# A change to a kernel

A Trainium2 kernel in raw Bass. Each change is traced through the code before it is run; then its result is given, and at the end why.

## The inputs

From the reference program:

~~~python
kernel_name = 'mk_sandwich_d1_jaxref_r8_9905da'
_drawn_inputs = setup_inputs
def setup_inputs(seed: int=0):
    np.random.seed(seed)
    _w = jnp.asarray
    def _L0_attn_setup():
        import jax, jax.numpy as jnp
        import numpy as np
        B, N, D = (8, 256, 128)
        key = jax.random.key(seed)
        k1, k2, k3, k4 = jax.random.split(key, 4)
        data = jax.random.normal(k1, (B, N, D), dtype=jnp.float32)
        W1 = jax.random.normal(k2, (1, D), dtype=jnp.float32) * 0.02
        b1 = jnp.zeros((D,), dtype=jnp.float32)
        W2 = jax.random.normal(k3, (2 * D, D), dtype=jnp.float32) * 0.02
        return {'data': data, 'W1': W1, 'b1': b1, 'W2': W2}
    _L0_attn_in = _L0_attn_setup()
    def _L0_ffn_setup():
        import jax, jax.numpy as jnp
        import numpy as np
        D_IN, D_HID = (128, 512)
        def _ternary(key, shape):
            return jax.random.randint(key, shape, -1, 2).astype(jnp.float32)
        def _tlin(x, w, s):
            return jnp.einsum('bsi,oi->bso', x, w) * s
        key = jax.random.key(seed)
        ks = jax.random.split(key, 12)
        inv = lambda fan: 1.0 / np.sqrt(fan).astype(np.float32)
        return {'x': jax.random.normal(ks[0], (4, 256, D_IN), dtype=jnp.float32), 'w1_w': _ternary(ks[1], (D_HID, D_IN)), 'w1_s': jax.random.uniform(ks[2], (D_HID,), dtype=jnp.float32) * inv(D_IN), 'w2_w': _ternary(ks[3], (D_HID, D_IN)), 'w2_s': jax.random.uniform(ks[4], (D_HID,), dtype=jnp.float32) * inv(D_IN), 'h1_w': _ternary(ks[5], (D_HID, D_HID)), 'h1_s': jax.random.uniform(ks[6], (D_HID,), dtype=jnp.float32) * inv(D_HID), 'h2_w': _ternary(ks[7], (D_HID, D_HID)), 'h2_s': jax.random.uniform(ks[8], (D_HID,), dtype=jnp.float32) * inv(D_HID), 'w3_w': _ternary(ks[9], (D_IN, D_HID)), 'w3_s': jax.random.uniform(ks[10], (D_IN,), dtype=jnp.float32) * inv(D_HID)}
    _L0_ffn_in = _L0_ffn_setup()
    _d = {'L0_attn_data': _L0_attn_in['data'], 'L0_attn_W1': _L0_attn_in['W1'], 'L0_attn_b1': _L0_attn_in['b1'], 'L0_attn_W2': _L0_attn_in['W2'], 'L0_ffn_w1_w': _L0_ffn_in['w1_w'], 'L0_ffn_w1_s': _L0_ffn_in['w1_s'], 'L0_ffn_w2_w': _L0_ffn_in['w2_w'], 'L0_ffn_w2_s': _L0_ffn_in['w2_s'], 'L0_ffn_h1_w': _L0_ffn_in['h1_w'], 'L0_ffn_h1_s': _L0_ffn_in['h1_s'], 'L0_ffn_h2_w': _L0_ffn_in['h2_w'], 'L0_ffn_h2_s': _L0_ffn_in['h2_s'], 'L0_ffn_w3_w': _L0_ffn_in['w3_w'], 'L0_ffn_w3_s': _L0_ffn_in['w3_s']}
    _x0 = _d['L0_attn_data']
    _d['L0_attn_data'] = jax.random.normal(jax.random.fold_in(jax.random.key(seed), 1), (2, 1024, 128), dtype=_x0.dtype)
    del _x0
    return _d
def setup_inputs(seed=0):
    import zlib
    import numpy as np
    out = dict(_drawn_inputs(seed))
    spreads = {'L0_attn_b1': (0.0, 0.269)}
    factors = {}
    for name, (base, spread) in spreads.items():
        noise = np.random.default_rng([zlib.crc32(name.encode()), seed]).standard_normal(out[name].shape)
        drawn = base * np.exp(spread * noise) if base else spread * noise
        out[name] = jnp.asarray(drawn.astype(out[name].dtype))
    for name, factor in factors.items():
        out[name] = (out[name] * factor).astype(out[name].dtype)
    return out
~~~

## The kernel

This version passes the check below. Parts that the changes do not touch are left out, as marked.

~~~python
from contextlib import ExitStack
import concourse.bass as bass
from concourse import mybir
ALU = mybir.AluOpType
ACT = mybir.ActivationFunctionType
AX = mybir.AxisListType
F32 = mybir.dt.float32
F16 = mybir.dt.float16
I32 = mybir.dt.int32
U16 = mybir.dt.uint16
P = 128
EPS = 1e-5
MIN_SQ = 1e-12
N_SCALE = 256.0
W_SCALE = 64.0
LO_SCALE = 2048.0
WARM_UP = 16
A_SCALE = 4096.0
GT = 4
GW = GT * P
def build(nc, data, identity, cols, attn_w, up_w, h1_w, h2_w, w3_w, s3_row, out):
    D = data.shape[1]
    HID = w3_w.shape[0]
    assert D == P
    M = HID // P
    G = data.shape[0] // GW
    BG = 2
    B = G // BG
    BT = BG * GT
    BW = BG * GW
    NR = BG * GT
    UP_TURNS = BG * M
    NS = 2 * HID // 512 + 2 * M + M * D // 512
    x_dram = data.rearrange("(g p t) d -> g p t d", p=P, t=GT)
    out_dram = out.rearrange("(g p t) d -> g p t d", p=P, t=GT)
    with ExitStack() as ctx:
        def sb(name, shape, dt=F32):
            return ctx.enter_context(nc.sbuf_tensor(name, shape, dt))
        def sem(name):
            return ctx.enter_context(nc.semaphore(name))
# ... lines 41 to 69 left out
        root3 = sb("root3", [P, GT // 2])
        gq = sb("gq", [P, G, GT])
        base = sb("base", [P, 3, G, GT])
        rstd = sb("rstd", [P, 3, G, GT])
# ... lines 74 to 82 left out
        z_pos = sb("z_pos", [P, 2, GW])
        sp = sb("sp", [P, 2, GW])
        sp_hi = sb("sp_hi", [P, 2, GW], F16)
        sp_lo = sb("sp_lo", [P, 2, GW], F16)
        y = sb("y", [P, 2, GT, D])
        y2 = sb("y2", [P, 2, GT, D])
        a_hi = sb("a_hi", [P, G, GW], F16)
        a_lo = sb("a_lo", [P, G, GW], F16)
        silu_f = sb("silu_f", [P, 4, GW])
        gelu_f = sb("gelu_f", [P, 4, GW])
        ho_hi = sb("ho_hi", [P, BG, M, GW], F16)
        ho_lo = sb("ho_lo", [P, BG, M, GW], F16)
        he_hi = sb("he_hi", [P, BG, M, GW], F16)
        he_lo = sb("he_lo", [P, BG, M, GW], F16)
        sink = sb("sink", [P, 2 * G * M + M])
        ps_row = ctx.enter_context(nc.psum_tensor("ps_row", [P, 2, 512], F32))
        ps_two = ctx.enter_context(nc.psum_tensor("ps_two", [P, 2, 512], F32))
        ps_up = ctx.enter_context(nc.psum_tensor("ps_up", [P, 4, 512], F32))
        x_in = [sem(f"x_in{g}") for g in range(G)]
        x0_rest_in = sem("x0_rest_in")
        ident_in, cols_in, aw_in, s3_in, up_in, h1_in, h2_in, w3_in = (
            sem(n) for n in ("ident_in", "cols_in", "aw_in", "s3_in", "up_in", "h1_in", "h2_in", "w3_in"))
        ones_set = sem("ones_set")
        warm_set = sem("warm_set")
        pool_step = sem("pool_step")
        vec_step = sem("vec_step")
        z_abs_ready = sem("z_abs_ready")
        z_exp_ready = sem("z_exp_ready")
        rstd_ready = [None] + [sem(f"rstd_ready{n}") for n in (1, 2, 3)]
        centred3 = sem("centred3")
        base_ready = [sem(f"base_ready{n}") for n in range(4)]
        root_ready = sem("root_ready")
        root3_ready = sem("root3_ready")
# ... lines 116 to 153 left out
        up_ready = sem("up_ready")
        silu_done = sem("silu_done")
        gate_done = sem("gate_done")
        up_hi_ready = sem("up_hi_ready")
        up_lo_ready = sem("up_lo_ready")
        hid_ready = sem("hid_ready")
        gelu_done = sem("gelu_done")
        hid_hi_ready = sem("hid_hi_ready")
        hid_lo_ready = sem("hid_lo_ready")
        down_ready = sem("down_ready")
        down_read = sem("down_read")
        half_ready = sem("half_ready")
        out_stored = sem("out_stored")
        off_up = 0
        off_hid = [2 * HID, 2 * HID + M * HID]
        off_w3 = 2 * HID + 2 * M * HID
        blocks = [(off_up, off_hid[0], up_in), (off_hid[0], off_hid[1], h1_in),
                  (off_hid[1], off_w3, h2_in), (off_w3, off_w3 + M * D, w3_in)]
        parts = [(c, min(1024, c1 - c)) for c0, c1, _ in blocks for c in range(c0, c1, 1024)]
        act_high = [(c, loaded) for c0, c1, loaded in blocks[:2] for c in range(c0, c1, 1024)]
        vec_high = [i for i, (c, _) in enumerate(parts) if c >= off_hid[1]]
        def scaled(c):
            return c - 2 * HID
        def half_cols(h):
            return slice(0, GW) if h is None else slice(h * GW // 2, (h + 1) * GW // 2)
        def tiles(h):
            return range(GT) if h is None else range(h * GT // 2, (h + 1) * GT // 2)
        turns = []
        last_downs = []
        for b in range(B):
            last = (b + 1) * BG - 1
            for layer in range(2):
                for g in range(b * BG, last + 1):
                    halves = (0, 1) if layer == 1 and g == G - 1 else (None,)
                    for h in halves:
                        for m in range(M):
                            if layer == 1 and g == last and m == 2:
                                if b == B - 1:
                                    last_downs.append(("down", last, 0) if h == 1 else ("down", last - 1, None))
                                else:
                                    turns.append(("down", last - 1, None))
                            turns.append(("hidden", layer, g, m, h))
            (turns if b < B - 1 else last_downs).append(("down", last, None if b < B - 1 else 1))
        hids = [turn[1:] for turn in turns if turn[0] == "hidden"]
        downs = [turn[1:] for turn in turns + last_downs if turn[0] == "down"]
        def hid_index(layer, g, m, h=None):
            return hids.index((layer, g, m, h))
        def down_bank(g, h=None):
            if g < G - BG:
                return ps_two[:, turns.index(("down", g, h)) % 2]
            return ps_row[:, last_downs.index(("down", g, h)) % 2]
        def turn_read(turn):
            kind, *what = turns[turn]
            if kind == "down":
                return down_read, downs.index(tuple(what)) + 1
            return gelu_done, hids.index(tuple(what)) + 1
        def gate_tile(n):
            return gate_f[:, n % 4]
        def row_bank(g):
            return ps_two[:, g] if g < BG else ps_row[:, g % BG]
        def row_tiles(g):
            return row_bank(g).rearrange("p (t d) -> p t d", t=GT)
        def n_bank(g):
            return ps_two[:, g % BG]
        def up_bank(m, j):
            return ps_up[:, 2 * ((m + 1) % 2) + j]
        block = ctx.enter_context(nc.Block())
        @block.sync
        def _(sync):
            sync.dma_start(x[:, 0, 0:GT // 2], x_dram[0][:, 0:GT // 2]).then_inc(x_in[0], 16)
            sync.dma_start(x[:, 1], x_dram[1]).then_inc(x_in[1], 16)
            sync.dma_start(ident[:], identity).then_inc(ident_in, 16)
            sync.dma_start(x[:, 2], x_dram[2]).then_inc(x_in[2], 16)
            sync.dma_start(x[:, 3], x_dram[3]).then_inc(x_in[3], 16)
            sync.dma_start(aw[:].rearrange("p (k n) -> p k n", k=2), attn_w).then_inc(aw_in, 16)
            sync.dma_start(col[:], cols).then_inc(cols_in, 16)
            sync.dma_start(wf[:, 0:off_hid[0]], up_w).then_inc(up_in, 16)
            for off, w, s in ((off_hid[0], h1_w, h1_in), (off_hid[1], h2_w, h2_in)):
                sync.dma_start(wf[:, off:off + M * HID].rearrange("p (k n) -> p k n", k=M),
                               w.rearrange("(k p) n -> p k n", p=P)).then_inc(s, 16)
            sync.dma_start(wf[:, off_w3:off_w3 + M * D].rearrange("p (k n) -> p k n", k=M),
                           w3_w.rearrange("(k p) n -> p k n", p=P)).then_inc(w3_in, 16)
            sync.dma_start(s3b[:], s3_row.partition_broadcast(P)).then_inc(s3_in, 16)
            for g in range(BG):
                sync.wait_ge(half_ready, 2 * (g + 1))
                sync.dma_start(out_dram[g], x1[:, g]).then_inc(out_stored, 16)
            for g in range(BG, G):
                for half in range(2):
                    sync.wait_ge(half_ready, 2 * g + half + 1)
                    t = slice(half * GT // 2, (half + 1) * GT // 2)
                    sync.dma_start(out_dram[g][:, t], x1[:, g, t]).then_inc(out_stored, 16)
            sync.wait_ge(out_stored, 16 * (BG + 2 * (G - BG)))
        @block.gpsimd
        def _(pool):
            steps = [0]
            def step(ins):
                steps[0] += 1
                ins.then_inc(pool_step, 1)
                return steps[0]
            def row_length(g):
                pool.wait_ge(pow0_ready, g + 1)
                s = step(nc.gpsimd.tensor_tensor(gq[:, g], pow0[:, g, 0:GT], pow0[:, g, GT:2 * GT], ALU.mult))
                pool.wait_ge(pool_step, s)
                nc.gpsimd.tensor_tensor(gq[:, g], gq[:, g], base0[:, g, 0:GT], ALU.mult).then_inc(gq_ready, 1)
            def rstd_pow(n, g, h=None):
                pool.wait_ge(base_ready[n], g + 1)
                t = slice(tiles(h)[0], tiles(h)[-1] + 1)
                nc.gpsimd.tensor_tensor(rstd[:, n - 1, g, t], base[:, n - 1, g, t], neg_half[:, t],
                                        ALU.pow).then_inc(rstd_ready[n], 1)
            def normalise(n, g, src, dst, r, ts, done):
                s = step(nc.gpsimd.tensor_scalar(neg_mean[:, n, g], mv[:, n, g, :, 0], -1.0, 0.0,
                                                 ALU.mult, ALU.add))
                pool.wait_ge(pool_step, s)
                for t in ts:
                    ins = nc.gpsimd.tensor_scalar(dst[:, t], src[:, t], neg_mean[:, n, g, t:t + 1], r[:, t:t + 1],
                                                  ALU.add, ALU.mult)
                ins.then_inc(done, 1)
            def n_rows(g):
                pool.wait_ge(pow0_ready, g + 1)
                normalise(0, g, x[:, g], nrm[:, g], pow0[:, g, 0:GT], range(GT), n_rows_pool)
            def shift(g):
                pool.wait_ge(base_ready[2], g + 1)
                s = step(nc.gpsimd.tensor_scalar(neg_mean[:, 2, g], mv[:, 2, g, :, 0], -1.0, 0.0,
                                                 ALU.mult, ALU.add))
                pool.wait_ge(rstd_ready[2], g + 1)
                pool.wait_ge(pool_step, s)
                nc.gpsimd.tensor_tensor(shift2[:, g], neg_mean[:, 2, g], rstd[:, 1, g],
                                        ALU.mult).then_inc(shift2_ready, 1)
            nc.gpsimd.memset(warm[:], 0.0).then_inc(warm_set, 1)
            nc.gpsimd.memset(ones[:], 1.0).then_inc(ones_set, 1)
            pool.wait_ge(pool_step, step(nc.gpsimd.memset(neg_half[:], -0.5)))
            n_rows(2)
            n_rows(3)
            row_length(0)
            row_length(1)
            row_length(2)
            row_length(3)
            rstd_pow(1, 0)
            rstd_pow(2, 0)
            rstd_pow(1, 1)
            rstd_pow(2, 1)
            rstd_pow(1, 2)
            rstd_pow(1, 3)
            rstd_pow(2, 2)
            shift(2)
            rstd_pow(2, 3)
            shift(3)
            rstd_pow(3, 0)
            rstd_pow(3, 1)
            rstd_pow(3, 2)
            rstd_pow(3, 3, 0)
        @block.scalar
        def _(act):
            def root(g):
                act.wait_ge(base_ready[0], g + 1)
                nc.scalar.activation(root0[:, g], base0[:, g], ACT.Sqrt).then_inc(root_ready, 1)
            def last_root(h):
                act.wait_ge(base_ready[3], G + h)
                t = slice(tiles(h)[0], tiles(h)[-1] + 1)
                nc.scalar.activation(root3[:], base[:, 2, G - 1, t], ACT.Sqrt).then_inc(root3_ready, 1)
            def n_rows(g, ts):
                act.wait_ge(shift0_ready, 1)
                for t in ts:
                    ins = nc.scalar.activation(nrm[:, g, t], x[:, g, t], ACT.Identity, bias=shift0[:, t:t + 1],
                                               scale=pow0[:, g, t:t + 1])
                ins.then_inc(n_rows_act, 1)
            def n_high(g):
                act.wait_ge(nT_ready, g + 1)
                nc.scalar.copy(n_hi[:, g * GW:(g + 1) * GW], n_bank(g)).then_inc(n_hi_ready, 1)
            def relu_sums(b, rs):
                for i in rs:
                    n = b * NR + i
                    act.wait_ge(sim_ready, n + 1)
                    if n >= 2:
                        act.wait_ge(relu_done, n - 1)
                    pair = ps_up[:, 2 * (n % 2):2 * (n % 2) + 2].rearrange("p a n -> p (a n)")
                    nc.scalar.activation(relu_sink[:, n % 2], pair, ACT.Relu,
                                         accum_out=rows[:, b, i:i + 1]).then_inc(relu_done, 1)
            def attn_weights_high():
                act.wait_ge(aw_c_ready, 1)
                nc.scalar.copy(aw_hi[:], aw_c[:]).then_inc(aw_hi_ready, 1)
            def weights_high(i):
                c, loaded = act_high[i]
                act.wait_ge(loaded, 16)
                nc.scalar.activation(w_hi[:, c:c + 1024], wf[:, c:c + 1024], ACT.Copy,
                                     scale=W_SCALE).then_inc(w_hi_act, 1)
            def weights_scaled(i):
                c, loaded = act_high[i]
                act.wait_ge(loaded, 16)
                nc.scalar.activation(w_his[:, scaled(c):scaled(c) + 1024], wf[:, c:c + 1024], ACT.Copy,
                                     scale=W_SCALE / LO_SCALE).then_inc(w_his_act, 1)
            def norm2(g):
                act.wait_ge(shift2_ready, g - BG + 1)
                for t in range(GT):
                    ins = nc.scalar.activation(nrm[:, g, t], x1[:, g, t], ACT.Identity, bias=shift2[:, g, t:t + 1],
                                               scale=rstd[:, 1, g, t:t + 1])
                ins.then_inc(norm2_act, 1)
            def z_size(g):
                act.wait_ge(count_ready, g + 1)
                act.wait_ge(colk_ready, 1)
                if g >= 2:
                    act.wait_ge(sp_ready, g - 1)
                w1c, b1c = colk[:, 4 * M:4 * M + 1], col[:, 4 * M + 1:4 * M + 2]
                nc.scalar.activation(z_abs[:, g % 2], ps_row[:, g % 2], ACT.Abs, bias=b1c,
                                     scale=w1c).then_inc(z_abs_ready, 1)
            def z_positive(g):
                act.wait_ge(z_abs_ready, g + 1)
                w1c, b1c = colk[:, 4 * M:4 * M + 1], col[:, 4 * M + 1:4 * M + 2]
                nc.scalar.activation(z_pos[:, g % 2], ps_row[:, g % 2], ACT.Relu, bias=b1c,
                                     scale=w1c).then_inc(z_read, 1)
            def softplus_exp(g):
                z = z_abs[:, g % 2]
                act.wait_ge(z_abs_ready, g + 1)
                nc.scalar.activation(z, z, ACT.Exp, scale=-1.0).then_inc(z_exp_ready, 1)
            def softplus_ln(g):
                z = z_abs[:, g % 2]
                act.wait_ge(z_exp_ready, g + 1)
                nc.scalar.activation(z, z, ACT.Ln, bias=1.0).then_inc(softplus_log, 1)
            def a_high(g):
                act.wait_ge(aT_ready, g + 1)
                nc.scalar.activation(a_hi[:, g], row_bank(g), ACT.Copy, scale=A_SCALE).then_inc(a_hi_ready, 1)
            def silu(g, ms):
                for m in ms:
# ... lines 377 to 380 left out
                    if g < BG:
                        nc.scalar.activation(silu_f[:, n % 4], up_bank(m, 0), ACT.Silu,
                                             scale=colk[:, m:m + 1]).then_inc(silu_done, 1)
                    else:
                        nc.scalar.activation(silu_f[:, n % 4], up_bank(m, 0), ACT.Tanh,
                                             scale=colk[:, 4 * M + 1 + m:4 * M + 2 + m]).then_inc(silu_done, 1)
            def up_hi(g, m):
                n = M * g + m
                act.wait_ge(gate_done, n + 1)
                if g >= BG:
                    act.wait_ge(down_ready, g - BG + 1)
                nc.scalar.activation(ho_hi[:, g % BG, m], gate_tile(n), ACT.Copy,
                                     scale=1.0 / LO_SCALE).then_inc(up_hi_ready, 1)
            def gelu(layer, g, ms=range(M), h=None):
                dst = (he_hi, ho_hi)[layer]
                scale = colk[:, (2 + layer) * M:(3 + layer) * M]
                for m in ms:
                    n = hid_index(layer, g, m, h)
                    src = ps_two[:, turns.index(("hidden", layer, g, m, h)) % 2, half_cols(h)]
                    act.wait_ge(hid_ready, n + 1)
                    nc.scalar.activation(dst[:, g % BG, m, half_cols(h)], src, ACT.Gelu,
                                         scale=scale[:, m:m + 1]).then_inc(hid_hi_ready, 1)
                    if n >= 4:
                        act.wait_ge(hid_lo_ready, n - 3)
                    nc.scalar.activation(gelu_f[:, n % 4, half_cols(h)], src, ACT.Gelu,
                                         scale=scale[:, m:m + 1]).then_inc(gelu_done, 1)
            nc.scalar.dma_start(x[:, 0, GT // 2:GT], x_dram[0][:, GT // 2:GT]).then_inc(x0_rest_in, 16)
            root(0)
            n_rows(0, [0, 1])
            root(1)
            n_rows(0, [2, 3])
# ... lines 412 to 520 left out
            gelu(1, 2, [3])
            gelu(1, 3, [0], 0)
            gelu(1, 3, [1], 0)
            gelu(1, 3, [2], 0)
            gelu(1, 3, [3], 0)
            gelu(1, 3, [0], 1)
            gelu(1, 3, [1], 1)
            gelu(1, 3, [2], 1)
            gelu(1, 3, [3], 1)
            last_root(1)
        @block.tensor
        def _(pe):
            def n_transpose(g):
                if g == 0:
                    pe.wait_ge(ident_in, 16)
                if g == 0:
                    pe.wait_ge(n_rows_act, 2)
                elif g < BG:
                    pe.wait_ge(n_rows_vec, g)
                else:
                    pe.wait_ge(n_rows_pool, g - 1)
                    pe.wait_ge(n_lo_ready, g - 1)
                for t in range(GT):
                    mm = nc.tensor.transpose(n_bank(g)[:, t * P:(t + 1) * P], nrm[:, g, t], ident[:])
                mm.then_inc(nT_ready, 1)
# ... lines 546 to 558 left out
            def similarity(b, rs):
                for i in rs:
                    sim_half(b, i, 0)
                    sim_half(b, i, 1)
            def counter(g):
# ... lines 564 to 573 left out
                mm.then_inc(count_ready, 1)
            def row_product(dst, hi, lo, w, first):
                for t in range(GT):
                    o = dst[:, t * P:(t + 1) * P]
# ... lines 578 to 584 left out
            def attn_data(g):
                if g == 0:
                    pe.wait_ge(aw_lo_ready, 1)
                pe.wait_ge(n_lo_ready, g + 1)
                if g < BG:
                    pe.wait_ge(n_lo_ready, g + 3)
                else:
                    pe.wait_ge(z_read, g + 1)
                c = slice(g * GW, (g + 1) * GW)
                row_product(row_bank(g), n_hi[:, c], n_lo[:, c], slice(0, D), True).then_inc(pa_ready, 1)
            def attn_counter(g):
                pe.wait_ge(sp_hi_ready, g + 1)
                pe.wait_ge(sp_lo_ready, g + 1)
                pe.wait_ge(data_scaled, g + 1)
                row_product(row_bank(g), sp_hi[:, g % 2], sp_lo[:, g % 2],
                            slice(D, 2 * D), False).then_inc(pb_ready, 1)
            def a_transpose(g):
                if g < BG:
                    pe.wait_ge(norm2_vec, g + 1)
                else:
                    pe.wait_ge(norm2_act, g - BG + 1)
                for t in range(GT):
                    mm = nc.tensor.transpose(row_bank(g)[:, t * P:(t + 1) * P], nrm[:, g, t], ident[:])
                mm.then_inc(aT_ready, 1)
            def product(dst, w_col, w_for_lo, hi, lo, first, last, general):
                w = slice(w_col, w_col + P)
                nc.tensor.matmul(dst, w_hi[:, w], hi, start=first, stop=False)
                if general:
                    nc.tensor.matmul(dst, w_lo[:, w], hi, start=False, stop=False)
                return nc.tensor.matmul(dst, w_for_lo, lo, start=False, stop=last)
            def low_parts(general, off):
                if general:
                    pe.wait_ge(w_lo_ready, sum(c < off for c, _ in parts))
            def up(g, general, ms=range(M)):
# ... lines 619 to 622 left out
                for m in ms:
# ... lines 624 to 628 left out
                    for j in range(2):
                        c = off_up + j * HID + m * P
                        product(up_bank(m, j), c, w_hi[:, c:c + P], a_hi[:, g], a_lo[:, g],
                                True, True, general).then_inc(up_ready, 1)
            def hidden(layer, g, general, ms=range(M), h=None):
                src_hi, src_lo = ((ho_hi, ho_lo), (he_hi, he_lo))[layer]
                low_parts(general, off_hid[layer] + M * HID)
                if layer == 0:
                    pe.wait_ge(w_hi_act, len(act_high))
                    pe.wait_ge(w_his_act, len(act_high) - 1)
                else:
                    pe.wait_ge(w_his_vec, len(vec_high) - 1)
                for m in ms:
                    turn = turns.index(("hidden", layer, g, m, h))
                    if turn >= 2:
                        pe.wait_ge(*turn_read(turn - 2))
                    else:
                        pe.wait_ge(a_lo_ready, turn + 1)
                    for k in range(M):
                        if m == 0 and layer == 0:
                            pe.wait_ge(up_hi_ready, M * g + k + 1)
                            pe.wait_ge(up_lo_ready, M * g + k + 1)
                        elif m == 0:
                            pe.wait_ge(hid_hi_ready, hid_index(0, g, k) + 1)
                            pe.wait_ge(hid_lo_ready, hid_index(0, g, k) + 1)
                        c = off_hid[layer] + k * HID + m * P
                        mm = product(ps_two[:, turn % 2, half_cols(h)], c, w_his[:, scaled(c):scaled(c) + P],
                                     src_hi[:, g % BG, k, half_cols(h)], src_lo[:, g % BG, k, half_cols(h)], k == 0,
                                     k == M - 1, general)
                    mm.then_inc(hid_ready, 1)
            def down(g, general, h=None):
                low_parts(general, off_w3 + M * D)
                pe.wait_ge(w_his_vec, len(vec_high))
                if g < G - BG:
                    pe.wait_ge(*turn_read(turns.index(("down", g, h)) - 2))
                elif last_downs.index(("down", g, h)) < 2:
                    pe.wait_ge(a_lo_ready, G)
                else:
                    pe.wait_ge(down_read, BG + last_downs.index(("down", g, h)) - 1)
                for k in range(M):
                    pe.wait_ge(hid_hi_ready, hid_index(1, g, k, h) + 1)
                    pe.wait_ge(hid_lo_ready, hid_index(1, g, k, h) + 1)
                    w = slice(off_w3 + k * D, off_w3 + (k + 1) * D)
                    ws = slice(scaled(w.start), scaled(w.stop))
                    for t in tiles(h):
                        o = down_bank(g, h)[:, t * P:(t + 1) * P]
                        c = slice(t * P, (t + 1) * P)
                        hi, lo = ho_hi[:, g % BG, k, c], ho_lo[:, g % BG, k, c]
                        nc.tensor.matmul(o, hi, w_hi[:, w], start=(k == 0 and t == tiles(h)[0]), stop=False)
                        if general:
                            nc.tensor.matmul(o, hi, w_lo[:, w], start=False, stop=False)
                        mm = nc.tensor.matmul(o, lo, w_his[:, ws], start=False,
                                              stop=(k == M - 1 and t == tiles(h)[-1]))
                mm.then_inc(down_ready, 1)
            def flag_total():
                pe.wait_ge(lo_any_ready, 1)
                pe.wait_ge(ones_set, 1)
                nc.tensor.matmul(ps_row[0:1, 1, 0:2], lo_any[:, 0:1], ones[:, 0:2], start=True,
                                 stop=True).then_inc(lo_all_ready, 1)
            def flag_value():
                pe.wait_ge(flag_ready, 1)
                return pe.value_load(flag[0:1, 0:1].bitcast(I32), min_val=0, max_val=2**31 - 1)
            def ffn(general):
# ... lines 692 to 745 left out
                hidden(1, 3, general, [0], 0)
                down(2, general)
                hidden(1, 3, general, [1], 0)
                hidden(1, 3, general, [2], 0)
                hidden(1, 3, general, [3], 0)
                hidden(1, 3, general, [0], 1)
                hidden(1, 3, general, [1], 1)
                down(3, general, 0)
                hidden(1, 3, general, [2], 1)
                hidden(1, 3, general, [3], 1)
                down(3, general, 1)
            def keep_busy(n):
                for _ in range(n):
                    nc.tensor.matmul(ps_row[:, 1], warm[:, 0:P], warm[:], start=True, stop=True)
            pe.wait_ge(warm_set, 1)
            keep_busy(WARM_UP)
            n_transpose(0)
            n_transpose(1)
            sim_half(0, 0, 0)
            sim_half(0, 0, 1)
            sim_half(0, 1, 0)
# ... lines 767 to 797 left out
        def _(dve):
            steps = [0]
            def step(ins):
                steps[0] += 1
                ins.then_inc(vec_step, 1)
                return steps[0]
            def moments(n, g, src, ts=range(GT)):
                for t in ts:
                    s = step(nc.vector.bn_stats(stats[:, n, g % 2, t], src[:, t]))
                for t in ts:
                    dve.wait_ge(vec_step, s - ts[-1] + t)
                    e = step(nc.vector.bn_aggr(mv[:, n, g, t], stats[:, n, g % 2, t]))
                dve.wait_ge(vec_step, e)
            def moments_plus(n, g, src, eps, ts=range(GT)):
                moments(n, g, src, ts)
                t = slice(ts[0], ts[-1] + 1)
                nc.vector.tensor_scalar(base[:, n - 1, g, t], mv[:, n, g, t, 1], eps, None,
                                        ALU.add).then_inc(base_ready[n], 1)
            stats_step = {}
            def ln0_stats(g):
                dve.wait_ge(x_in[g], 16)
                for t in range(GT):
                    if g == 0 and t == GT // 2:
                        dve.wait_ge(x0_rest_in, 16)
                    stats_step[g] = step(nc.vector.bn_stats(stats[:, 0, g % 2, t], x[:, g, t]))
            def ln0(g):
                for t in range(GT):
                    dve.wait_ge(vec_step, stats_step[g] - (GT - 1) + t)
                    e = step(nc.vector.bn_aggr(mv[:, 0, g, t], stats[:, 0, g % 2, t]))
                dve.wait_ge(vec_step, e)
                var = mv[:, 0, g, :, 1]
                k = 1.0 / (N_SCALE * N_SCALE)
                step(nc.vector.tensor_scalar(small[:, g], var, EPS, MIN_SQ * k, ALU.add, ALU.mult))
                s = step(nc.vector.tensor_scalar(base0[:, g, GT:2 * GT], var, EPS, None, ALU.add))
                dve.wait_ge(vec_step, s)
                nc.vector.scalar_tensor_tensor(out=base0[:, g, 0:GT], in0=var, scalar=D * k, in1=small[:, g],
                                               op0=ALU.mult, op1=ALU.max).then_inc(base_ready[0], 1)
            def inverse_root(g):
                dve.wait_ge(root_ready, g + 1)
                nc.vector.reciprocal(pow0[:, g], root0[:, g]).then_inc(pow0_ready, 1)
                if g == 0:
                    dve.wait_ge(pow0_ready, 1)
                    nc.vector.scalar_tensor_tensor(out=shift0[:], in0=mv[:, 0, 0, :, 0], scalar=-1.0,
                                                   in1=pow0[:, 0, 0:GT], op0=ALU.mult,
                                                   op1=ALU.mult).then_inc(shift0_ready, 1)
            def n_rows(g):
                dve.wait_ge(pow0_ready, g + 1)
                for t in range(GT):
                    ins = nc.vector.tensor_scalar(nrm[:, g, t], x[:, g, t], mv[:, 0, g, t, 0:1],
                                                  pow0[:, g, t:t + 1], ALU.subtract, ALU.mult)
                ins.then_inc(n_rows_vec, 1)
            def n_low(g):
                dve.wait_ge(n_hi_ready, g + 1)
                c = slice(g * GW, (g + 1) * GW)
                nc.vector.tensor_tensor(n_lo[:, c], n_bank(g), n_hi[:, c], ALU.subtract).then_inc(n_lo_ready, 1)
            def softplus_sum(g):
                dve.wait_ge(softplus_log, g + 1)
                dve.wait_ge(z_read, g + 1)
                if g >= 2:
                    dve.wait_ge(sp_lo_ready, g - 1)
                nc.vector.tensor_tensor(sp[:, g % 2], z_abs[:, g % 2], z_pos[:, g % 2], ALU.add).then_inc(sp_ready, 1)
            def softplus_hi(g):
                dve.wait_ge(sp_ready, g + 1)
                if g >= 2:
                    dve.wait_ge(pb_ready, g - 1)
                nc.vector.tensor_copy(sp_hi[:, g % 2], sp[:, g % 2]).then_inc(sp_hi_ready, 1)
            def softplus_low(g):
                dve.wait_ge(sp_hi_ready, g + 1)
                nc.vector.tensor_tensor(sp_lo[:, g % 2], sp[:, g % 2], sp_hi[:, g % 2],
                                        ALU.subtract).then_inc(sp_lo_ready, 1)
            def scale_data(g):
                dve.wait_ge(pa_ready, g + 1)
                dve.wait_ge(gq_ready, g + 1)
                nc.vector.tensor_tensor(row_tiles(g), row_tiles(g),
                                        gq[:, g].unsqueeze(2).to_broadcast([P, GT, D]), ALU.mult).then_inc(data_scaled, 1)
            def attn_moments(g):
                dve.wait_ge(pb_ready, g + 1)
                moments_plus(1, g, row_tiles(g), EPS * W_SCALE * W_SCALE)
            def centre3(g, ts):
                t = slice(ts[0], ts[-1] + 1)
                nc.vector.tensor_tensor(y2[:, g % 2, t], y[:, g % 2, t],
                                        mv[:, 3, g, t, 0].unsqueeze(2).to_broadcast([P, len(ts), D]),
                                        ALU.subtract).then_inc(centred3, 1)
            def residual(g):
                dve.wait_ge(rstd_ready[1], g + 1)
                for t in range(GT):
                    s = step(nc.vector.scalar_tensor_tensor(out=x1[:, g, t], in0=row_tiles(g)[:, t],
                                                            scalar=rstd[:, 0, g, t:t + 1], in1=x[:, g, t],
                                                            op0=ALU.mult, op1=ALU.add))
                dve.wait_ge(vec_step, s)
            def moments2(g):
                moments_plus(2, g, x1[:, g], EPS)
            def norm2(g):
                dve.wait_ge(rstd_ready[2], g + 1)
                for t in range(GT):
                    ins = nc.vector.tensor_scalar(nrm[:, g, t], x1[:, g, t], mv[:, 2, g, t, 0:1],
                                                  rstd[:, 1, g, t:t + 1], ALU.subtract, ALU.mult)
                ins.then_inc(norm2_vec, 1)
            def scaled_low(dst, src, hi, n):
                return nc.vector.tensor_tensor_reduce(dst, src, hi, LO_SCALE, 0.0, ALU.subtract, ALU.max,
                                                      sink[:, n:n + 1])
            def a_low(g):
                dve.wait_ge(a_hi_ready, g + 1)
                nc.vector.scalar_tensor_tensor(out=a_lo[:, g], in0=row_bank(g), scalar=A_SCALE, in1=a_hi[:, g],
                                               op0=ALU.mult, op1=ALU.subtract).then_inc(a_lo_ready, 1)
            def gate(g, m):
# ... lines 904 to 910 left out
                if g >= BG:
                    dve.wait_ge(vec_step, step(nc.vector.scalar_tensor_tensor(
                        out=silu_f[:, n % 4], in0=silu_f[:, n % 4], scalar=1.0, in1=up_bank(m, 0), op0=ALU.add,
                        op1=ALU.mult)))
# ... lines 915 to 917 left out
            def gate_low(g, m):
                n = M * g + m
                dve.wait_ge(up_hi_ready, n + 1)
                nc.vector.scalar_tensor_tensor(out=ho_lo[:, g % BG, m], in0=ho_hi[:, g % BG, m],
                                               scalar=-LO_SCALE, in1=gate_tile(n), op0=ALU.mult,
                                               op1=ALU.add).then_inc(up_lo_ready, 1)
            def hid_low(layer, g, ms=range(M), h=None):
                src, dst = ((he_hi, he_lo), (ho_hi, ho_lo))[layer]
                for m in ms:
                    n = hid_index(layer, g, m, h)
                    dve.wait_ge(gelu_done, n + 1)
                    scaled_low(dst[:, g % BG, m, half_cols(h)], gelu_f[:, n % 4, half_cols(h)], src[:, g % BG, m, half_cols(h)], n).then_inc(hid_lo_ready, 1)
            def ffn_out(g, h=None):
                dve.wait_ge(down_ready, downs.index((g, h)) + 1)
                if g == 0:
                    dve.wait_ge(s3_in, 16)
                ts = tiles(h)
                nc.vector.tensor_tensor(y[:, g % 2, ts[0]:ts[-1] + 1],
                                        down_bank(g, h)[:, half_cols(h)].rearrange("p (t d) -> p t d", t=len(ts)),
                                        s3b[:].unsqueeze(1).to_broadcast([P, len(ts), D]),
                                        ALU.mult).then_inc(down_read, 1)
            def ffn_moments(g, h=None):
                dve.wait_ge(down_read, downs.index((g, h)) + 1)
                moments_plus(3, g, y[:, g % 2], EPS * W_SCALE * W_SCALE, tiles(h))
                centre3(g, tiles(h))
            def result(g, h=None):
                ts = tiles(h)
                if h == 1:
                    dve.wait_ge(root3_ready, 1)
                    t = slice(ts[0], ts[-1] + 1)
                    dve.wait_ge(vec_step, step(nc.vector.reciprocal(rstd[:, 2, g, t], root3[:])))
                else:
                    dve.wait_ge(rstd_ready[3], g + 1)
                dve.wait_ge(centred3, g + 1 + (h or 0))
                for t in ts:
                    ins = nc.vector.scalar_tensor_tensor(out=x1[:, g, t], in0=y2[:, g % 2, t],
                                                         scalar=rstd[:, 2, g, t:t + 1], in1=x1[:, g, t],
                                                         op0=ALU.mult, op1=ALU.add)
                    if t % 2:
                        ins.then_inc(half_ready, 1)
            def weights_high(i):
                c, w = parts[i]
                loaded = [s for c0, c1, s in blocks if c0 <= c < c1][0]
                dve.wait_ge(loaded, 16)
                nc.vector.tensor_scalar(w_hi[:, c:c + w], wf[:, c:c + w], W_SCALE, None,
                                        ALU.mult).then_inc(w_hi_vec, 1)
                nc.vector.tensor_scalar(w_his[:, scaled(c):scaled(c) + w], wf[:, c:c + w], W_SCALE / LO_SCALE, None,
                                        ALU.mult).then_inc(w_his_vec, 1)
            def weights_low(i):
                c, w = parts[i]
                if c < off_hid[1]:
                    dve.wait_ge(w_hi_act, i + 1)
                else:
                    dve.wait_ge(w_hi_vec, vec_high.index(i) + 1)
                nc.vector.scalar_tensor_tensor(out=w_lo[:, c:c + w], in0=wf[:, c:c + w], scalar=W_SCALE,
                                               in1=w_hi[:, c:c + w], op0=ALU.mult,
                                               op1=ALU.subtract).then_inc(w_lo_ready, 1)
            def weights_rest(i):
                c, w = parts[i]
                loaded = [s for c0, c1, s in blocks if c0 <= c < c1][0]
                dve.wait_ge(loaded, 16)
                s = step(nc.vector.tensor_reduce(lo_most[:, i:i + 1], wf[:].bitcast(U16)[:, 2 * c:2 * (c + w):2],
                                                 AX.X, ALU.max))
                if i == len(parts) - 1:
                    dve.wait_ge(vec_step, s)
                    nc.vector.tensor_reduce(lo_any[:], lo_most[:], AX.X, ALU.max).then_inc(lo_any_ready, 1)
            def flag_out():
                dve.wait_ge(lo_all_ready, 1)
                nc.vector.tensor_copy(flag[:], ps_row[0:1, 1, 0:1]).then_inc(flag_ready, 1)
            def attn_weights():
                dve.wait_ge(aw_in, 16)
                for k in range(2):
                    s = step(nc.vector.bn_stats(aw_stats[:, k], aw[:, k * D:(k + 1) * D]))
                dve.wait_ge(vec_step, s)
                for k in range(2):
                    s = step(nc.vector.bn_aggr(aw_mv[:, k], aw_stats[:, k]))
                dve.wait_ge(vec_step, s)
                for k in range(2):
                    ins = nc.vector.tensor_scalar(aw_c[:, k * D:(k + 1) * D], aw[:, k * D:(k + 1) * D],
                                                  aw_mv[:, k, 0:1], W_SCALE, ALU.subtract, ALU.mult)
                ins.then_inc(aw_c_ready, 1)
            def attn_weights_low():
                dve.wait_ge(aw_hi_ready, 1)
                nc.vector.tensor_tensor(aw_lo[:], aw_c[:], aw_hi[:], ALU.subtract).then_inc(aw_lo_ready, 1)
            def columns():
# ... lines 1003 to 1006 left out
                s = step(nc.vector.tensor_scalar(colk[:, 4 * M + 1:5 * M + 1], col[:, 0:M], 0.5 / (W_SCALE * A_SCALE), None,
                                                 ALU.mult))
                dve.wait_ge(vec_step, s)
                step(nc.vector.tensor_tensor(colk[:, 5 * M + 1:6 * M + 1], colk[:, 4 * M + 1:5 * M + 1],
                                             colk[:, M:2 * M], ALU.mult))
                step(nc.vector.tensor_scalar(colk[:, 2 * M:4 * M], col[:, 2 * M:4 * M], 1.0 / W_SCALE, None,
                                             ALU.mult))
                nc.vector.tensor_scalar(colk[:, 4 * M:4 * M + 1], col[:, 4 * M:4 * M + 1],
                                        1.0 / (N_SCALE * N_SCALE), None, ALU.mult).then_inc(colk_ready, 1)
            ln0_stats(0)
            ln0(0)
# ... lines 1018 to 1151 left out
            ffn_out(2)
            ffn_moments(2)
            hid_low(1, 3, [0], 0)
            hid_low(1, 3, [1], 0)
            hid_low(1, 3, [2], 0)
            result(2)
            hid_low(1, 3, [3], 0)
            hid_low(1, 3, [0], 1)
            ffn_out(3, 0)
            ffn_moments(3, 0)
            hid_low(1, 3, [1], 1)
            hid_low(1, 3, [2], 1)
            hid_low(1, 3, [3], 1)
            ffn_out(3, 1)
            ffn_moments(3, 1)
            result(3, 0)
            result(3, 1)
def kernel(**inputs):
    import numpy as np
    import concourse.bacc as bacc
    from concourse.bass_utils import run_bass_kernel_spmd
    f = {n.removeprefix("L0_"): np.asarray(a) for n, a in inputs.items()}
    tokens = f["attn_data"].reshape(-1, f["attn_data"].shape[-1])
    columns = [f[n].reshape(-1, P).T for n in ("ffn_w1_s", "ffn_w2_s", "ffn_h1_s", "ffn_h2_s", "attn_W1", "attn_b1")]
    arrays = {
        "data": tokens,
        "identity": np.eye(P, dtype=np.float32),
        "cols": np.concatenate(columns, axis=1),
        "attn_w": f["attn_W2"].reshape(2, P, P).transpose(1, 0, 2),
        "up_w": np.concatenate([f["ffn_w1_w"].T, f["ffn_w2_w"].T], axis=1),
        "h1_w": f["ffn_h1_w"].T,
        "h2_w": f["ffn_h2_w"].T,
        "w3_w": f["ffn_w3_w"].T,
        "s3_row": f["ffn_w3_s"],
    }
    arrays = {n: np.ascontiguousarray(a) for n, a in arrays.items()}
    nc = bacc.Bacc("TRN2", target_bir_lowering=False, num_devices=1)
    dram = [nc.dram_tensor(n, a.shape, mybir.dt.from_np(a.dtype), kind="ExternalInput").ap()
            for n, a in arrays.items()]
    out = nc.dram_tensor("out", tokens.shape, F32, kind="ExternalOutput").ap()
    build(nc, *dram, out)
    r = run_bass_kernel_spmd(nc, [arrays], core_ids=[0])
    return r.results[0]["out"].reshape(f["attn_data"].shape)
~~~

## The check

Each version is built for the chip and then run in the instruction-level simulator with its race detector on. The run must end, and the outputs must be finite and agree with the reference within bounds. A version can fail by a data race, a semaphore race, a deadlock, NaN or inf, wrong values, a read of memory that it has not written, or a refusal by the build. The simulator fills memory that was never written with NaN and refuses most reads of bytes that still belong to an earlier tile.

## Change 1, to the kernel above

~~~diff
--- before.py
+++ after.py
@@ -94,7 +94,7 @@
         ho_lo = sb("ho_lo", [P, BG, M, GW], F16)
         he_hi = sb("he_hi", [P, BG, M, GW], F16)
         he_lo = sb("he_lo", [P, BG, M, GW], F16)
-        sink = sb("sink", [P, 2 * G * M + M])
+        sink = sb("sink", [P, 2 * G * M + 2 * M])
         ps_row = ctx.enter_context(nc.psum_tensor("ps_row", [P, 2, 512], F32))
         ps_two = ctx.enter_context(nc.psum_tensor("ps_two", [P, 2, 512], F32))
         ps_up = ctx.enter_context(nc.psum_tensor("ps_up", [P, 4, 512], F32))
@@ -160,6 +160,7 @@
         gelu_done = sem("gelu_done")
         hid_hi_ready = sem("hid_hi_ready")
         hid_lo_ready = sem("hid_lo_ready")
+        last_hi_ready = sem("last_hi_ready")
         down_ready = sem("down_ready")
         down_read = sem("down_read")
         half_ready = sem("half_ready")
@@ -175,25 +176,26 @@
         def scaled(c):
             return c - 2 * HID
         def half_cols(h):
-            return slice(0, GW) if h is None else slice(h * GW // 2, (h + 1) * GW // 2)
+            return slice(tiles(h)[0] * P, (tiles(h)[-1] + 1) * P)
         def tiles(h):
-            return range(GT) if h is None else range(h * GT // 2, (h + 1) * GT // 2)
+            return range(GT) if h is None else range(*PIECES[h])
+        PIECES = ((0, 2), (2, 3), (3, 4))
         turns = []
         last_downs = []
         for b in range(B):
             last = (b + 1) * BG - 1
             for layer in range(2):
                 for g in range(b * BG, last + 1):
-                    halves = (0, 1) if layer == 1 and g == G - 1 else (None,)
-                    for h in halves:
+                    pieces = range(len(PIECES)) if layer == 1 and g == G - 1 else (None,)
+                    for h in pieces:
                         for m in range(M):
                             if layer == 1 and g == last and m == 2:
                                 if b == B - 1:
-                                    last_downs.append(("down", last, 0) if h == 1 else ("down", last - 1, None))
+                                    last_downs.append(("down", last, h - 1) if h else ("down", last - 1, None))
                                 else:
                                     turns.append(("down", last - 1, None))
                             turns.append(("hidden", layer, g, m, h))
-            (turns if b < B - 1 else last_downs).append(("down", last, None if b < B - 1 else 1))
+            (turns if b < B - 1 else last_downs).append(("down", last, None if b < B - 1 else len(PIECES) - 1))
         hids = [turn[1:] for turn in turns if turn[0] == "hidden"]
         downs = [turn[1:] for turn in turns + last_downs if turn[0] == "down"]
         def hid_index(layer, g, m, h=None):
@@ -238,11 +240,11 @@
                 sync.wait_ge(half_ready, 2 * (g + 1))
                 sync.dma_start(out_dram[g], x1[:, g]).then_inc(out_stored, 16)
             for g in range(BG, G):
-                for half in range(2):
-                    sync.wait_ge(half_ready, 2 * g + half + 1)
-                    t = slice(half * GT // 2, (half + 1) * GT // 2)
+                for h, ts in enumerate(PIECES if g == G - 1 else ((0, 2), (2, 4))):
+                    sync.wait_ge(half_ready, 2 * g + h + 1)
+                    t = slice(*ts)
                     sync.dma_start(out_dram[g][:, t], x1[:, g, t]).then_inc(out_stored, 16)
-            sync.wait_ge(out_stored, 16 * (BG + 2 * (G - BG)))
+            sync.wait_ge(out_stored, 16 * (BG + 2 * (G - 1 - BG) + len(PIECES)))
         @block.gpsimd
         def _(pool):
             steps = [0]
@@ -302,6 +304,7 @@
             rstd_pow(3, 1)
             rstd_pow(3, 2)
             rstd_pow(3, 3, 0)
+            rstd_pow(3, 3, 1)
         @block.scalar
         def _(act):
             def root(g):
@@ -310,7 +313,7 @@
             def last_root(h):
                 act.wait_ge(base_ready[3], G + h)
                 t = slice(tiles(h)[0], tiles(h)[-1] + 1)
-                nc.scalar.activation(root3[:], base[:, 2, G - 1, t], ACT.Sqrt).then_inc(root3_ready, 1)
+                nc.scalar.activation(root3[:, 0:1], base[:, 2, G - 1, t], ACT.Sqrt).then_inc(root3_ready, 1)
             def n_rows(g, ts):
                 act.wait_ge(shift0_ready, 1)
                 for t in ts:
@@ -398,8 +401,9 @@
                     n = hid_index(layer, g, m, h)
                     src = ps_two[:, turns.index(("hidden", layer, g, m, h)) % 2, half_cols(h)]
                     act.wait_ge(hid_ready, n + 1)
-                    nc.scalar.activation(dst[:, g % BG, m, half_cols(h)], src, ACT.Gelu,
-                                         scale=scale[:, m:m + 1]).then_inc(hid_hi_ready, 1)
+                    if not h:
+                        nc.scalar.activation(dst[:, g % BG, m, half_cols(h)], src, ACT.Gelu,
+                                             scale=scale[:, m:m + 1]).then_inc(hid_hi_ready, 1)
                     if n >= 4:
                         act.wait_ge(hid_lo_ready, n - 3)
                     nc.scalar.activation(gelu_f[:, n % 4, half_cols(h)], src, ACT.Gelu,
@@ -527,7 +531,11 @@
             gelu(1, 3, [1], 1)
             gelu(1, 3, [2], 1)
             gelu(1, 3, [3], 1)
-            last_root(1)
+            gelu(1, 3, [0], 2)
+            gelu(1, 3, [1], 2)
+            gelu(1, 3, [2], 2)
+            gelu(1, 3, [3], 2)
+            last_root(2)
         @block.tensor
         def _(pe):
             def n_transpose(g):
@@ -666,7 +674,10 @@
                 else:
                     pe.wait_ge(down_read, BG + last_downs.index(("down", g, h)) - 1)
                 for k in range(M):
-                    pe.wait_ge(hid_hi_ready, hid_index(1, g, k, h) + 1)
+                    if h:
+                        pe.wait_ge(last_hi_ready, (h - 1) * M + k + 1)
+                    else:
+                        pe.wait_ge(hid_hi_ready, hid_index(1, g, k, h) + 1)
                     pe.wait_ge(hid_lo_ready, hid_index(1, g, k, h) + 1)
                     w = slice(off_w3 + k * D, off_w3 + (k + 1) * D)
                     ws = slice(scaled(w.start), scaled(w.stop))
@@ -753,7 +764,12 @@
                 down(3, general, 0)
                 hidden(1, 3, general, [2], 1)
                 hidden(1, 3, general, [3], 1)
+                hidden(1, 3, general, [0], 2)
+                hidden(1, 3, general, [1], 2)
                 down(3, general, 1)
+                hidden(1, 3, general, [2], 2)
+                hidden(1, 3, general, [3], 2)
+                down(3, general, 2)
             def keep_busy(n):
                 for _ in range(n):
                     nc.tensor.matmul(ps_row[:, 1], warm[:, 0:P], warm[:], start=True, stop=True)
@@ -926,6 +942,10 @@
                 for m in ms:
                     n = hid_index(layer, g, m, h)
                     dve.wait_ge(gelu_done, n + 1)
+                    if h:
+                        nc.vector.tensor_copy(dst[:, g % BG, m, half_cols(h)],
+                                              gelu_f[:, n % 4, half_cols(h)]).then_inc(last_hi_ready, 1)
+                        dve.wait_ge(last_hi_ready, (h - 1) * M + m + 1)
                     scaled_low(dst[:, g % BG, m, half_cols(h)], gelu_f[:, n % 4, half_cols(h)], src[:, g % BG, m, half_cols(h)], n).then_inc(hid_lo_ready, 1)
             def ffn_out(g, h=None):
                 dve.wait_ge(down_ready, downs.index((g, h)) + 1)
@@ -942,18 +962,18 @@
                 centre3(g, tiles(h))
             def result(g, h=None):
                 ts = tiles(h)
-                if h == 1:
+                if h == 2:
                     dve.wait_ge(root3_ready, 1)
                     t = slice(ts[0], ts[-1] + 1)
-                    dve.wait_ge(vec_step, step(nc.vector.reciprocal(rstd[:, 2, g, t], root3[:])))
+                    dve.wait_ge(vec_step, step(nc.vector.reciprocal(rstd[:, 2, g, t], root3[:, 0:1])))
                 else:
-                    dve.wait_ge(rstd_ready[3], g + 1)
+                    dve.wait_ge(rstd_ready[3], g + 1 + (h or 0))
                 dve.wait_ge(centred3, g + 1 + (h or 0))
                 for t in ts:
                     ins = nc.vector.scalar_tensor_tensor(out=x1[:, g, t], in0=y2[:, g % 2, t],
                                                          scalar=rstd[:, 2, g, t:t + 1], in1=x1[:, g, t],
                                                          op0=ALU.mult, op1=ALU.add)
-                    if t % 2:
+                    if t % 2 or t == ts[-1]:
                         ins.then_inc(half_ready, 1)
             def weights_high(i):
                 c, w = parts[i]
@@ -1162,10 +1182,17 @@
             hid_low(1, 3, [1], 1)
             hid_low(1, 3, [2], 1)
             hid_low(1, 3, [3], 1)
+            hid_low(1, 3, [0], 2)
+            hid_low(1, 3, [1], 2)
             ffn_out(3, 1)
             ffn_moments(3, 1)
             result(3, 0)
+            hid_low(1, 3, [2], 2)
+            hid_low(1, 3, [3], 2)
             result(3, 1)
+            ffn_out(3, 2)
+            ffn_moments(3, 2)
+            result(3, 2)
 def kernel(**inputs):
     import numpy as np
     import concourse.bacc as bacc
~~~

### Trace

1. The diff in order.
   - `sink` grows to 2*G*M + 2*M columns. A new semaphore `last_hi_ready` appears.
   - `half_cols`, `tiles` and `PIECES` cut group 3 into tiles 0-1, 2 and 3. `turns` and `last_downs` follow.
   - sync stores three pieces of group 3 and waits for a new total.
   - Pool gains `rstd_pow(3, 3, 1)`.
   - `last_root` writes `root3[:, 0:1]` and is called with 2.
   - `gelu` drops its high write for h of 1 or 2, and four calls are added.
   - `down` waits on `last_hi_ready` for h of 1 or 2. Hidden and down calls for piece 2 are added.
   - `hid_low` gains a `tensor_copy`.
   - `result` changes its branch, its wait value and its increment. The DVE tail is extended.

2. Sizes: 2048 tokens give G=4, BG=2, B=2, M=4. Hidden turns are 16 in block 0 and 8+4+12=24 in block 1, 40 in all. `sink` has 32+8=40 columns, so n=39 fits. The growth is 16 bytes a partition.

3. Columns: piece 0 is 0:256, piece 1 is 256:384, piece 2 is 384:512, and None is 0:512. `PIECES` is defined before the first call of either helper.

4. Turn lists: block 0 has 18 turns. In block 1, group 3 piece 0 has turns 30-33 (hid 28-31), piece 1 has 34-37 (32-35) and piece 2 has 38-41 (36-39). `last_downs` is (2,None), (3,0), (3,1), (3,2), on `ps_row` banks 0,1,0,1. The printed PE tail issues the hidden calls in this order.

5. Could `down(3, 1)` overwrite bank 0 while group 2 is being read? It waits `down_read` >= 2+2-1=3, and the third increment is `ffn_out(2)`. `down(3, 2)` waits for 4, which is `ffn_out(3, 0)` leaving bank 1. Each group puts start on its first tile with k=0, and no other group is still accumulating in that bank. Closed.

6. Does the order deadlock? PE turn 38 waits `gelu_done` 35. ACT for n=34 waits `hid_lo_ready` 31, which DVE gives before `ffn_out(3, 0)`. DVE for n=37 needs `hid_ready` 38, issued before `down(3, 1)`. `down(3, 1)` needs `hid_lo_ready` 36, given before DVE blocks in `ffn_out(3, 1)`. The last, `down(3, 2)`, needs low 40, and both remaining `hid_low` calls precede `ffn_out(3, 2)`. No cycle.

7. Stores: `result(2)` leaves `half_ready` at 6. Pieces 0, 1 and 2 end at t=1, 2 and 3 and give 7, 8 and 9. Sync waits 7, 8 and 9. `out_stored` is 16*(2+2+3)=112, matching seven stores.

8. High counts: ACT raises `hid_hi_ready` for n=0..31 only. The largest wait, in `down(3, general, 0)`, is 32. For piece 1, `last_hi_ready` is awaited at 1..4, for piece 2 at 5..8. DVE gives 8 in that order.

9. Who writes `ho_hi` for pieces 1 and 2? In `hid_low`, `src, dst = ((he_hi, he_lo), (ho_hi, ho_lo))[layer]`, so for layer 1 `dst` is `ho_lo`. The added `nc.vector.tensor_copy(dst[...], gelu_f[...])` therefore writes `ho_lo`, and `ho_hi[:, 1, m, 256:512]` keeps the layer 0 gate value from `up_hi(3, m)`. The next instruction overwrites `ho_lo` with 2048*(gelu - stale high), after the `last_hi_ready` wait. `down` sums hi*64w + lo*64w/2048, which algebraically still gives 64w*gelu, but the remainder is now as large as the stale value and is rounded to fp16. Precision is lost. Whether that exceeds the check's bound is not settled by the printed lines. It is finite for modest gates and is ordered, so it is no race.

10. Bases of the last LayerNorm: `moments_plus(3, ...)` raises `base_ready[3]` once per call. Groups 0, 1 and 2 give 1, 2 and 3, and pieces 0, 1 and 2 of group 3 give 4, 5 and 6. ACT's `last_root(2)` waits G+2=6, so it reads `base[:, 2, 3, 3:4]` after its writer. That place closes.

11. Is Pool's new read of piece 1 equally guarded? `rstd_pow` is untouched: `pool.wait_ge(base_ready[n], g + 1)`. For `rstd_pow(3, 3, 0)` the wait is 4, the right value. For the added `rstd_pow(3, 3, 1)` it is again 4, although `tiles(1)` selects `base[:, 2, 3, 2:3]`, written by `ffn_moments(3, 1)` together with the increment to 5.

12. Does anything else order the two? Pool's previous instruction is `rstd_pow(3, 3, 0)`, which waits for the same 4, and Pool waits for nothing after it. On DVE, between `ffn_moments(3, 0)` and `ffn_moments(3, 1)`, stand five `hid_low` calls and `ffn_out(3, 1)`. They wait on `gelu_done`, `last_hi_ready` and `down_ready`, none of which Pool raises. `result(3, 0)`, which waits `rstd_ready[3]` >= 4, comes after the write, and `result(3, 1)`, which waits for 5, comes later still. So the Pool read and the DVE write of the same bytes are unordered in both directions.

13. In time, Pool wakes at 4 and reads a column nobody has written, since no earlier call covers group 3 tile 2 of `base[:, 2]`. The simulator's fill makes it NaN, and its power goes to `rstd[:, 2, 3, 2:3]`, which `result(3, 1)` multiplies into the output. The Trainium skill's architecture page says the engines run in parallel and synchronize only through semaphores, so queue positions on Pool and DVE give no order here.

14. The rest: `result(3, 1)` waits `rstd_ready[3]` 5 and `centred3` 5, both reachable. `reciprocal` from `root3[:, 0:1]` matches a one-column target. The copy is fp32 to fp16 in SBUF on VectorE, which is legal.

15. Weighing: two faults stand. The copy into `ho_lo` costs precision in pieces 1 and 2 and could show only at the output comparison. The wait of 4 for piece 1's base is one increment short on every schedule, an unordered Pool read against a DVE write. It would also appear as an unwritten read and NaN, but with the race detector on, the conflict of the two accesses is the expected first report.

Verdict before the run: it fails with a data race (chance of passing: 2 in 100).

### Result

The version read memory that it had not written, or went out of bounds.

~~~text
RuntimeError: Attempt to read data for sbuf tensor base (id: 37) accessed memory that's uninitialized
~~~

## Trying a fix

Steps 11 to 13 found this: `base` (id: 37) is read uninitialized where `rstd_pow(3, 3, 1)` waits for 4 instead of 5 on `base_ready[3]`. The wait must add the piece index. The patch also changes step 9's copy to write `src`, that is `ho_hi`.

~~~diff
--- before.py
+++ after.py
@@ -259,5 +259,5 @@
                 nc.gpsimd.tensor_tensor(gq[:, g], gq[:, g], base0[:, g, 0:GT], ALU.mult).then_inc(gq_ready, 1)
             def rstd_pow(n, g, h=None):
-                pool.wait_ge(base_ready[n], g + 1)
+                pool.wait_ge(base_ready[n], g + 1 + (h or 0))
                 t = slice(tiles(h)[0], tiles(h)[-1] + 1)
                 nc.gpsimd.tensor_tensor(rstd[:, n - 1, g, t], base[:, n - 1, g, t], neg_half[:, t],
@@ -944,5 +944,5 @@
                     dve.wait_ge(gelu_done, n + 1)
                     if h:
-                        nc.vector.tensor_copy(dst[:, g % BG, m, half_cols(h)],
+                        nc.vector.tensor_copy(src[:, g % BG, m, half_cols(h)],
                                               gelu_f[:, n % 4, half_cols(h)]).then_inc(last_hi_ready, 1)
                         dve.wait_ge(last_hi_ready, (h - 1) * M + m + 1)
~~~

Pool now reads tile 2's base only after `ffn_moments(3, 1)` raises 5. DVE needs the matching `rstd_ready[3]` of 5 only in `result(3, 1)`, so no cycle arises. Writing `ho_hi` comes after the layer 0 products that read it, since `gelu_done` follows them, and `down` waits for `last_hi_ready`. Calls with h of None or 0 keep their waits. Some risk remains in left-out lines or a fault hidden by the first. Chance of passing: 90 in 100.

The patched version passed the check.

The simulator reported no unwritten read or race in that run; the patched version was not run on a chip. The new wait cures the fault with no surplus order and gives up no part of the change. The copy into `src` went in together with it, and this run proves neither its need nor the harm of the old copy. `last_root(2)` already waits for 6, so it needs no mending.

## Why change 1 failed

The code gives the rule: where nothing else orders a read after the write it needs, its wait must count an increment that shows that write complete, here the one attached to it. Before the change, the last LayerNorm used `rstd_pow` in group 3 for piece 0 alone, where `g + 1` was that count.

A chip could be harmed too (not run): by the Trainium skill's architecture page engines synchronize only through semaphores. Nothing holds Pool's read back until the write, so Pool could take leftover bytes, and `result(3, 1)` would then scale an output tile by their power.

The trace in hindsight. Steps 11 to 13 found the cause. Step 15 misnamed its first symptom: "with the race detector on, the conflict of the two accesses is the expected first report". It assumed, without checking, that a race is reported before an unwritten read. Step 13 already held the evidence: "reads a column nobody has written". The read comes first, and `ffn_moments(3, 1)` is still several calls away; a pair needs the later write as well.

Step 13 also expected the fill to travel on as NaN; the simulator stopped at the read.

Step 9 is right that the added copy writes `ho_lo` and leaves `ho_hi` with the gate value. The failing run stopped before the output comparison, and the patched version writes `ho_hi`, so neither run shows whether the bound would have tolerated the loss. Its phrase "as large as the stale value" is inexact: the stored remainder is 2048 times the difference of gelu and stale value, so both set its size.

To carry over. When a change splits a group into more pieces and adds a call of a helper for a later piece, recount that helper's wait for the new piece against the increment on its writer. If the bytes have no earlier writer and the read comes well before the write, expect this simulator to report an uninitialized read rather than a race.
